# A change to a kernel

A Trainium2 kernel in raw Bass. Each change is traced through the code before it is run; then its result is given, and at the end why.

## The inputs

From the reference program:

~~~python
kernel_name = 'mk_adj_preln_d4_adj_512_2d96b9'
~~~

The reference program's inputs, by name, type and shape:

~~~text
x: float32 [3327, 512]
adj: int32 [3327, 3327]
L0_gnn_W_self: float32 [512, 512]
L0_gnn_b_self: float32 [512]
L0_gnn_W_nb: float32 [512, 512]
L0_gnn_b_nb: float32 [512]
L0_gnn_W_comb: float32 [1024, 512]
L0_gnn_b_comb: float32 [512]
L1_gnn_W: float32 [8, 512, 64]
L1_gnn_a: float32 [8, 128]
L2_gnn_W: float32 [4, 128, 128]
L2_gnn_a: float32 [4, 256]
L3_gnn_W: float32 [512, 512]
L3_gnn_a1: float32 [512]
L3_gnn_a2: float32 [512]
~~~

## The kernel

This version passes the check below. Parts that the changes do not touch are left out, as marked.

~~~python
import concourse.bass as bass
from concourse import mybir
from contextlib import ExitStack
N, D, P = 3327, 512, 128
NT = 26
LAST = N - (NT - 1) * P
NEG = -9000000000000000.0
HEADS = [1, 8, 4, 1]
FP32 = mybir.dt.float32
I32 = mybir.dt.int32
BF16 = mybir.dt.bfloat16
FP16 = mybir.dt.float16
# ... lines 13 to 15 left out
AX = mybir.AxisListType
# ... lines 17 to 21 left out
HALF = 256
# ... lines 23 to 27 left out
SLOTS = [sum(t < n for n in TILES_WITH) for t in range(NT)]
TOTAL = sum(SLOTS)
ORDERS = [[0, 1, 2, 3, 4, 5, 6, 16, 17, 7, 8, 9, 10, 11, 12, 13, 14, 15, 18, 19, 20, 21, 22, 23, 24, 25], [24, 22, 23, 20, 21, 18, 19, 16, 17, 15, 13, 14, 11, 12, 10, 8, 9, 6, 7, 4, 5, 0, 1, 2, 3, 25], [24, 22, 23, 20, 21, 18, 19, 16, 17, 15, 13, 14, 11, 12, 10, 8, 9, 6, 7, 4, 5, 0, 1, 2, 3, 25], [24, 22, 23, 20, 21, 18, 19, 16, 17, 15, 13, 14, 11, 12, 10, 8, 9, 6, 7, 4, 5, 0, 1, 2, 3, 25]]
FIRST = [[sum(SLOTS[t] for t in order[:s]) for s in range(NT + 1)] for order in ORDERS]
NS = 32
# ... lines 33 to 59 left out
    def wait(self):
        if self.n:
            self.e.wait_ge(self.sem, self.n)
# ... lines 63 to 66 left out
def places():
    base, before, held, at = {}, {}, [None] * NS, 0
    for l in range(4):
        for s, t in enumerate(ORDERS[l]):
            if at + SLOTS[t] > NS:
                at = 0
# ... lines 73 to 78 left out
def dense(nc, ctx, g, dr):
    f, WE, st, ident = g["f"], g["WE"], g["small"], g["ident"]
    S = Signals(nc, ctx, "n_")
# ... lines 82 to 84 left out
    WH = f(13312, NT * D).rearrange("p (t o) -> p t o", o=D)
    base = 13312 * 2
    DB, U = f(base, N), f(base + 3328, N)
    ADJ = f(base + 6656, N).bitcast(I32)
    V = f(base + 9984, N)
    PT = f(base + 13312, NT * P).rearrange("p (t i) -> p t i", i=P)
    WDB = f(base + 13312, 4 * P).rearrange("p (k i) -> p k i", i=P)
    assert base + 13312 + NT * P <= g["arena_words"]
    XT, YT, VT, H, HT, BI = (f(base + D * k, D) for k in range(6))
# ... lines 94 to 104 left out
    def sync(e):
        def at(i):
            return bass.ds(nc.s_assert_within(i * P - ((i + 7) >> 5), 0, N - P, skip_runtime_bounds_check_because="i < 26"), P)
        def move(dst, src, **how):
            e.dma_start(dst, src, **how).then_inc(S["moved"], 16)
# ... lines 110 to 123 left out
        for l in range(4):
            NH, F = HEADS[l], D // HEADS[l]
# ... lines 126 to 162 left out
    def tensor(e):
        def product(w, n):
            for k in range(4):
                last = e.matmul(ps[:, 0:n], HT[:, k * P:(k + 1) * P], w(k), start=k == 0, stop=k == 3)
            return last
        for l in range(4):
            NH, F = HEADS[l], D // HEADS[l]
# ... lines 170 to 172 left out
            with e.Fori(0, NT):
                got(e, "tensor_turn")
                for k in range(4):
                    last = e.transpose(ps[:, k * P:(k + 1) * P], H[:, k * P:(k + 1) * P], ident)
                last.then_inc(S["vector_turn"], 1)
# ... lines 178 to 182 left out
                else:
                    product(lambda k: WE[:, l - 1, k, 8:8 + NH], NH).then_inc(S["vector_turn"], 1)
            for h in range(NH):
                if l:
                    for q, (j, n) in enumerate(columns):
                        got(e, "tensor_turn")
                        for k in range(4):
                            last = e.matmul(ps[:, 0:n], WDB[:, k, :], hT[:, k, j:j + n], start=k == 0, stop=k == 3)
                        last.then_inc(S["vector_turn"], 1)
                with e.Fori(0, NT):
                    for c, js in groups:
                        got(e, "tensor_turn")
                        for j, n in js:
                            last = e.transpose(ps[0:n, (j - c) * P:(j - c + 1) * P], U[:, j * P:j * P + n], ident)
                        last.then_inc(S["vector_turn"], 1)
                    got(e, "tensor_turn")
                    for j in range(NT):
                        n = rows(j)
                        last = e.matmul(ps2[:, 0:F], PT[0:n, j, :], WH[0:n, j, h * F:(h + 1) * F], start=j == 0, stop=j == NT - 1)
                    last.then_inc(S["vector_turn"], 1)
    def vector(e):
        def v(instruction):
            step(e, "v_step", instruction)
        def add_rows(l):
# ... lines 207 to 217 left out
            e.tensor_tensor(XT, XT, YT, ALU.add).then_inc(S["sync_turn"], 1)
# ... lines 219 to 221 left out
        for l in range(4):
            NH, F = HEADS[l], D // HEADS[l]
# ... lines 224 to 226 left out
            with e.Fori(0, NT):
# ... lines 228 to 237 left out
                e.tensor_copy(HT, ps).then_inc(S["sync_turn"], 1)
# ... lines 239 to 241 left out
                if l == 0:
                    e.tensor_tensor(YT, ps, BI, ALU.add).then_inc(S["sync_turn"], 1)
                else:
                    e.tensor_copy(st[:, 16:16 + NH], ps[:, 0:NH]).then_inc(S["sync_turn"], 1)
            for h in range(NH):
                if l:
                    got(e, "vector_turn")
                    e.tensor_copy(WDB, WE[:, l - 1, :, h:h + 1].broadcast_to([P, 4, P])).then_inc(S["tensor_turn"], 1)
                    for q, (j, n) in enumerate(columns):
                        got(e, "vector_turn")
                        after = "tensor_turn" if q < len(columns) - 1 else "sync_turn"
                        e.tensor_copy(DB[:, j:j + n], ps[:, 0:n]).then_inc(S[after], 1)
                with e.Fori(0, NT):
# ... lines 255 to 270 left out
                    for c, js in groups:
                        got(e, "vector_turn")
                        full = [j for j, n in js if n == P]
                        last = e.tensor_copy(PT[:, c:c + len(full), :], ps[:, 0:len(full) * P].rearrange("p (t i) -> p t i", i=P))
                        for j, n in js[len(full):]:
                            last = e.tensor_copy(PT[0:n, j, :], ps[0:n, (j - c) * P:(j - c + 1) * P])
                        last.then_inc(S["tensor_turn"], 1)
                    got(e, "vector_turn")
                    e.tensor_scalar(V[:, 0:F], ps2[:, 0:F], st[:, 12:13], None, ALU.mult).then_inc(S["sync_turn"], 1)
        with e.Fori(0, NT):
            add_rows(4)
    def scalar(e):
        for l in range(4):
# ... lines 284 to 289 left out
            for h in range(HEADS[l] if l else 0):
# ... lines 291 to 293 left out
    return dict(sync=sync, tensor=tensor, vector=vector, scalar=scalar)
def edges(nc, ctx, g, dr):
    f, psum = g["f"], g["psum"]
    ident, WE = g["ident"], g["WE"]
    S = Signals(nc, ctx, "s_")
    g["flag_set"] = S["flag"]
    at = [0]
    def take(n, shape=None, dt=None):
        v = f(at[0], n)
        at[0] += n
        if dt is not None:
            v = v.bitcast(dt)
        return v if shape is None else v.rearrange(shape[0], **shape[1])
    by_tile = lambda n: ("p (t c) -> p t c", dict(t=NT))
    X = take(NT * D, ("p (t o) -> p t o", dict(o=D)))
    WLF = [take(4 * WIDE) for _ in range(2)]
    W0 = [w[:, 0:4 * D].rearrange("p (k o) -> p k o", k=4) for w in WLF]
    WL = [w.rearrange("p (k a o) -> p k a o", k=4, a=2) for w in WLF]
    R = take(NT * LROW, by_tile(LROW))
    lists_at = at[0]
    LR = take(NT * LROW, by_tile(LROW))
    IDX, IDP, NID = take(NT * NK, by_tile(NK), U32), take(NT * NK, by_tile(NK), U32), take(NT, None, U32)
    EMPTY = take(NT * NK, by_tile(NK))
    assert at[0] - lists_at >= NSEG * PART // 2
    MARK = [f(lists_at, NSEG * PART // 2).bitcast(FP16)]
    SM = take(2 * NT * 8, ("p (a t h) -> p a t h", dict(a=2, h=8)))
    COUNT, FOUND, DEG, RDEG, CAP = (take(NT) for _ in range(5))
    HS = take(4 * NT, ("p (k t) -> p k t", dict(k=4)))
    B3, ones16 = take(HALF, None, BF16), take(P // 2, None, BF16)
    UPPER = take(P)
    NCL = NK + 1
    CLASS = take(NCL)
    KIND, AHEAD, ONES = take(NCL * NT), take(NCL * NT + 1), take(NCL * NT)
    RANK, RANK8 = take(NT), take(NT * 8, ("p (t c) -> p t c", dict(c=8)))
    RANKI, TILEI, TILEF, ADDR = take(NT, None, I32), take(NT, None, I32), take(NT), take(NT, None, U32)
    PICK, COLUMN, CAND2, tmp16 = take(NSEG * 8, None, U32), take(NSEG * 8), take(NSEG * 8), take(NK)
    START, EIGHT = take(NSEG), take(4, None, FP16)
    ST6, MV = take(NT * 6, ("p (t c) -> p t c", dict(c=6))), take(NT * 2, ("p (t c) -> p t c", dict(c=2)))
    RS, NM, HV, TT = take(NT), take(NT), take(NT), take(NT)
    hsum, mrow, fl, LONE = take(4), take(ROW), take(5), take(NT - 1)
    small = [take(20) for _ in range(2)]
    HH = [take(D) for _ in range(2)]
# ... lines 336 to 341 stand in the diff
    at[0] = ring
    S1, S2, PA, PB = (take(4 * D, ("p (k o) -> p k o", dict(k=4))) for _ in range(4))
    MARK += [take(NSEG * PART // 2, None, FP16) for _ in range(2)]
    RAW2 = take(D)
    ADJ = [take(NSEG * SEG)]
    TO = [WO[0][:, 0:D], WO[1][:, 0:D], take(D), take(D)]
# ... lines 348 to 354 stand in the diff
    XV = [take(2 * D) for _ in range(NX)]
    E = [take(NK * 8) for _ in range(2)]
    most, rden = take(16), take(16)
    Y = [take(D) for _ in range(2)]
    assert at[0] <= g["arena_words"], at[0]
# ... lines 360 to 365 stand in the diff
    first = [(1.7, ("turn", 0))] + [(3.5, ("mix", 0, k)) for k in range(4)] + [(3.5, ("bias", 0))]
    second = [(1.7, ("turn", 1))] + [(3.5, ("mix", 1, k)) for k in range(4)] + [(4.4, ("bias", 1))]
    own_work = [(1.95, ("own", t, part)) for t in range(NT) for part in range(2)]
# ... lines 369 to 374 left out
    JOBS[18].append(("turn", 3))
    BANKS = [("turn", 0), ("mix", 0), ("turn", 1), ("mix", 1), ("turn", 3)]
# ... lines 377 to 391 left out
    SETUP = dict(ident=2, xpad=3, mark=9, eight=10, start=11, id=13, upper=15, mrow=20, ones=21, we=22, ones16=23, classes=24, line=25,
                 sm=26, cap=26 + len(set(SLOTS)))
    def bank(kind, which, k):
        return 4 * BANKS.index((kind, which)) + k
# ... lines 396 to 399 left out
    def start_pieces(e, name, t, dst, src):
        for q, (a, b) in enumerate(pieces(t)):
            e.dma_start(dst(a, b), src(a, b)).then_inc(S[f"{name}_{q}"], 16)
    def wait_gather(e, l, s):
        e.wait_ge(S[f"gather{s % 8}"], 16 * (sum(SLOTS[t] for i in range(l) for t in ORDERS[i][s % 8::8]) + sum(SLOTS[t] for t in ORDERS[l][s % 8:s + 1:8])))
    def wait_used(e, l, s, k):
# ... lines 406 to 408 left out
        elif l < 3:
# ... lines 410 to 428 left out
    def wait_products(e, m):
        if m < NT:
            e.wait_ge(S["own_self"], m + 1)
# ... lines 432 to 439 left out
    def sync(e):
# ... lines 441 to 447 left out
        def load_x(k):
            a, b = GROUPS[k]
            b = min(b, NT - 1)
            e.dma_start(X[:, a:b, :], dr["x"][a * P:b * P, :].rearrange("(t p) o -> p t o", p=P)).then_inc(S[f"x{k}"], 16)
            if k == 2:
                e.wait_ge(S["setup"], SETUP["xpad"])
                t = NT - 1
                start_pieces(e, "xc", t, lambda a, b: X[a:b, t, :], lambda a, b: dr["x"][t * P + a:t * P + b, :])
        def wl(i):
            e.wait_ge(S[("own_nb", "own_self")[i]], NT)
            e.wait_ge(S[f"pw{i}"], 16)
            e.wait_ge(S[f"pw{i + 2}"], 16)
            src = dr["PW"][i + 2].rearrange("p (k a o) -> p k a o", k=4, a=2)
            for a in range(2):
                e.dma_start(WL[i][:, :, a, 0:HALF], src[:, :, a, :]).then_inc(S[f"wl{i}"], 16)
        e.dma_start(g["brow"][0:1, 1, :], dr["b_comb"].rearrange("(a n) -> a n", a=1)).then_inc(S["bcomb"], 16)
        load_adj(0)
        e.dma_start(PA, dr["W_nb"].rearrange("(k p) o -> p k o", p=P)).then_inc(S["pa0"], 16)
        e.dma_start(PB, dr["W_comb"][D:2 * D, :].rearrange("(k p) o -> p k o", p=P)).then_inc(S["pb0"], 16)
        e.dma_start(g["bcol"], dr["b_nb"].rearrange("(k p) -> p k", p=P), allow_slow_non_contiguous=True).then_inc(S["bcol0"], 16)
# ... lines 468 to 470 left out
        e.wait_ge(S["setup"], SETUP["mrow"])
# ... lines 472 to 476 left out
        for t in range(NT + 1):
            if t + 3 < NT:
                load_adj(t + 3)
# ... lines 480 to 494 stand in the diff
        for t0, t1, n in ((0, NT - 1, P), (NT - 1, NT, LAST)):
            e.dma_start(dr["T"][0][t0 * P:t0 * P + (t1 - t0 - 1) * P + n, D:ROW].rearrange("(t p) c -> p t c", p=n),
                        RANK8[0:n, t0:t1, :]).then_inc(S["places"], 16)
        e.wait_ge(S["listed"], 16 * NT)
        e.dma_start(LR, dr["LIST"].rearrange("(p t) c -> p t c", t=NT)).then_inc(S["lists_in"], 16)
        wl(0)
        wl(1)
        for l in range(4):
            if l == 1:
                wait_products(e, 2 * NT - 1)
                e.wait_ge(S["mean"], 1)
                e.wait_ge(S["pw4"], 16)
                e.dma_start(WLF[0][:, 0:4 * D], dr["PW"][4]).then_inc(S["w_end"], 16)
            for s, t in enumerate(ORDERS[l] if l < 3 else []):
                buf = WO[s % 2]
                e.wait_ge(S["row" if l < 2 else "scored_row"], l * NT + s + 1)
# ... lines 511 to 515 left out
            elif l == 2:
                e.wait_ge(S["hsum"], 3)
                e.dma_start(dr["T"][3][N, 0:D].rearrange("(k p) -> p k", p=P), hsum, allow_slow_non_contiguous=True).then_inc(S["mean_out"], 16)
                e.dma_start(dr["T"][3][N:N + 1, D:ROW], mrow[0:1, HALF:HALF + 8]).then_inc(S["mean_out"], 16)
        for k in range(5):
            e.wait_ge(S[f"pw{k}"], 16)
        e.wait_ge(S["pb_out"], 16)
        e.wait_ge(S["out"], 16 * NT)
    def tensor(e):
        def prep_bank(n, fn):
            if n >= 2:
                e.wait_ge(S["bank_out"], n - 1)
# ... lines 528 to 530 left out
        def turn(which):
            src = PA
            e.wait_ge(S["w3" if which == 3 else f"pa{which}"], 16)
            e.wait_ge(S["setup"], SETUP["ident"])
            for k in range(4):
                prep_bank(bank("turn", which, k),
                          lambda to, c: e.transpose(to[:, c * P:(c + 1) * P], src[:, c, k * P:(k + 1) * P], ident))
        def mix(which, k):
            w = (PB, S2)[which]
            e.wait_ge(S["bank_out"], bank("turn", which, 3) + 1)
            e.wait_ge(S[f"pb{which}"], 16)
            prep_bank(bank("mix", which, k),
                      lambda to, c: e.matmul(to, S1[:, c, k * P:(k + 1) * P], w[:, c, :], start=c == 0, stop=c == 3))
        def bias(which):
            w = (PB, S2)[which]
            e.wait_ge(S[f"bcol{which}"], 16)
            e.wait_ge(S[f"pb{which}"], 16)
            for c in range(4):
                last = e.matmul(p_bias[0:1, :], g["bcol"][:, c:c + 1], w[:, c, :], start=which == 0 and c == 0, stop=False)
            last.then_inc(S["bias_mm"], 1)
            if which:
                e.wait_ge(S["bcomb"], 16)
                e.wait_ge(S["setup"], SETUP["ones"])
                e.matmul(p_bias[0:1, :], g["ones"][0:1, 0:1], g["brow"][0:1, 1, :], start=False, stop=True).then_inc(S["bias_sum"], 1)
        def turn_rows(src, n, m):
# ... lines 556 to 558 left out
            for k in range(4):
                last = e.transpose(to[:, k * P:k * P + n], src[0:n, k * P:(k + 1) * P], ident[0:n, 0:n])
            last.then_inc(S["tr"], 1)
        def node_tr(t, m, src=None):
            e.wait_ge(S["h"], m + 1)
            turn_rows((HH[m % 2] if m < NT else H) if src is None else src, rows(t), m)
        def own(t, part):
            n = rows(t)
            if t == 0 and part == 0:
                node_tr(0, 0)
                node_tr(1, 1)
                e.wait_ge(S["bank_out"], bank("mix", 0, 3) + 1)
# ... lines 571 to 574 left out
            for k in (2 * part, 2 * part + 1):
                last = e.matmul(p_own[t % 2][0:n, :], ht_of(t, t)[:, k, 0:n], W0[0][:, k, :], start=k == 0, stop=k == 3)
            if part:
                last.then_inc(S["own_nb"], 1)
            elif t + 2 < NT:
                node_tr(t + 2, t + 2)
        def own_self(s):
            t = ORDERS[0][s]
            n = rows(t)
            if s == 0:
                e.wait_ge(S["bank_out"], bank("mix", 1, 3) + 1)
                e.wait_ge(S["b3"], 3 * 16)
                e.wait_ge(S["setup"], SETUP["ones16"])
# ... lines 588 to 592 left out
            for k in range(4):
                e.matmul(p_own[s % 2][0:n, :], ht_of(t, t)[:, k, 0:n], W0[1][:, k, :], start=k == 0, stop=False)
            e.matmul(p_own[s % 2][0:n, :], ones16[0:3, 0:n], B3[0:3, :], start=False, stop=True).then_inc(S["own_self"], 1)
        def do(job):
            if job[0] == "turn":
                turn(job[1])
            elif job[0] == "mix":
                mix(job[1], job[2])
            elif job[0] == "bias":
# ... lines 602 to 604 left out
        for t in range(NT + 1):
            for job in JOBS[t]:
                do(job)
            if t == NT - 3:
                e.wait_ge(S["kinds"], 1)
                e.wait_ge(S["setup"], SETUP["ones"])
                e.wait_ge(S["bias_row"], 1)
                e.matmul(p_before, UPPER, KIND, start=True, stop=True)
# ... lines 613 to 626 stand in the diff
                    e.wait_ge(S["v_row"], NT)
                else:
                    e.wait_ge(S["scored_row"], m - NT - (1 if l == 0 else 0))
            for a in range(2):
                last = e.matmul(p_wh_of(l, s)[0:n, a, :], ht[:, k, 0:n], WL[l][:, k, a, :], start=k == 0, stop=k == 3)
            if k == 3:
                last.then_inc(S["proj"], 1)
        def scores_of(s):
            t, m = ORDERS[2][s], 3 * NT + s
            n = rows(t)
# ... lines 637 to 642 stand in the diff
            last.then_inc(S["proj"], 1)
        def sums(l, s, n):
            i, of = l * NT + s, units(l, ORDERS[l][s])
            if n == 0:
                if l == 1 and s < 3:
                    e.wait_ge(S["scored_row"], NT)
                    e.wait_ge(S["own_row"], NT)
                else:
                    wait_num_read(e, *(divmod(i - 3, NT) if s >= 3 else (l - 1, NT - 1)))
            e.wait_ge(S["weighed"], units_ahead(l, s) + n + 1)
            e.matmul(p_num[s % 3].rearrange("p (a o) -> p a o", a=2), ident, halves(GB[:, BASE[l, s] + of[n][0], :])[:, :, 0:HALF],
                     start=n == 0, stop=n == len(of) - 1).then_inc(S["summed"], 1)
        def mean(l):
            e.wait_ge(S["hsum"], l + 1)
            for a in range(2):
                for k in range(4):
# ... lines 659 to 664 stand in the diff
                products(0, s, k)
                if s + 1 < NT and k == 1:
# ... lines 667 to 672 stand in the diff
                if 0 <= r - 4 < NT:
                    node_tr(ORDERS[l][r - 4], (l + 1) * NT + r - 4, None if l == 1 else WO[(r - 4) % 2])
                n = len(units(l, ORDERS[l][r - 1])) if r - 1 < NT else 0
                for k in range(max(n, 4)):
                    if k < n:
                        sums(l, r - 1, k)
                    if l == 1 and k < 4 and 0 <= r - 4 < NT:
                        products(l, r - 4, k)
# ... lines 681 to 686 stand in the diff
            e.wait_ge(S["blended"], FIRST[3][s + 1])
            turn_rows(Y[s % 2], n, m)
            e.wait_ge(S["ht"], 4 * (m + 1))
            if s == 0:
                e.wait_ge(S["w_end"], 16)
# ... lines 692 to 695 left out
            for k in range(4):
                last = e.matmul(p_num[s % 3][0:n, :], HT[m % 2][:, k, 0:n], W0[0][:, k, :], start=k == 0, stop=k == 3)
            last.then_inc(S["proj"], 1)
    def scalar(e):
        def turn(which):
            if which == 1:
                e.wait_ge(S["bank_in"], bank("mix", 0, 3) + 1)
            if which == 3:
                e.wait_ge(S["bank_in"], bank("mix", 1, 3) + 1)
            for k in range(4):
                n = bank("turn", which, k)
                e.wait_ge(S["bank_in"], n + 1)
                e.activation(S1[:, k, :], p_prep[n % 2], ACT.Copy).then_inc(S["bank_out"], 1)
        def mix(which, k):
            n = bank("mix", which, k)
            e.wait_ge(S["bank_in"], n + 1)
            e.activation(W0[which][:, k, :], p_prep[n % 2], ACT.Copy).then_inc(S["bank_out"], 1)
        def bias(which):
            if which:
                e.wait_ge(S["bias_sum"], 1)
                e.activation(g["brow"][0:1, 0, :], p_bias[0:1, :], ACT.Copy).then_inc(S["bias_row"], 1)
        def node_h(to, t, m, scale, shift):
# ... lines 718 to 720 left out
            elif m >= 2:
                e.wait_ge(S["tr"], m - 1)
            e.activation(to[0:n, 0:D], X[0:n, t, :], ACT.Relu, bias=shift[0:n, :], scale=scale[0:n, :]).then_inc(S["h"], 1)
# ... lines 724 to 726 left out
        def node_ht(t, m, summed=True):
            n = rows(t)
            ht, src = ht_of(m, t), p_rows[m % 2]
# ... lines 730 to 732 left out
            if not summed:
                e.activation(ht[:, :, 0:n], src.rearrange("p (k i) -> p k i", k=4)[:, :, 0:n], ACT.Copy).then_inc(S["ht"], 4)
                return
            for k in range(4):
                e.activation(ht[:, k, 0:n], src[:, k * P:k * P + n], ACT.Copy, accum_out=HS[:, k, t:t + 1]).then_inc(S["ht"], 1)
        def own(t, part):
# ... lines 739 to 754 left out
            e.activation(TO[t % 4][0:n, :], p_own[t % 2][0:n, :], ACT.Copy).then_inc(S["own_row"], 1)
            e.wait_ge(S["own_row"], t + 1)
            start_pieces(e, f"tout{t % 4}", t, lambda a, b: dr["T"][0][t * P + a:t * P + b, 0:D], lambda a, b: TO[t % 4][a:b, :])
        def own_self(s):
            t = ORDERS[0][s]
            n = rows(t)
            e.wait_ge(S["own_self"], s + 1)
# ... lines 762 to 765 left out
            e.activation(WO[s % 2][0:n, 0:D], p_own[s % 2][0:n, :], ACT.Copy).then_inc(S["v_row"], 1)
            e.wait_ge(S["v_row"], s + 1)
            start_pieces(e, f"vout{s % 2}", t, lambda a, b: dr["XV"][t * P + a:t * P + b, 0:D], lambda a, b: WO[s % 2][a:b, 0:D])
        def mark(t):
# ... lines 770 to 772 left out
            else:
                e.wait_ge(S["setup"], SETUP["mark"])
# ... lines 775 to 778 left out
        for t in range(NT + 1):
            if t + 2 < NT:
                mark(t + 2)
            for job in JOBS[t]:
                if job[0] == "turn":
                    turn(job[1])
                elif job[0] == "mix":
                    mix(job[1], job[2])
                elif job[0] == "bias":
# ... lines 788 to 793 stand in the diff
                return
            w = c * SLOTS[ORDERS[l][s]] * HEADS[l]
            e.wait_ge(S["shifted"], j + 1)
            e.activation(E[j % 2][:, 0:w], E[j % 2][:, 0:w], ACT.Exp).then_inc(S["exp"], 1)
        def wait_row_free(l, s):
            if s >= 2:
                wait_stored(e, l, s - 2)
            elif l:
# ... lines 802 to 804 left out
        def products_out(l, s):
# ... lines 806 to 809 left out
            e.activation(halves(buf)[0:n, :, :], p_wh_of(l, s)[0:n, :, :], ACT.Copy).then_inc(S["row"], 1)
            e.activation(SM[0:n, (l + 1) % 2, t, :], p_wh_of(l, s)[0:n, 1, HALF:HALF + 8], ACT.Copy).then_inc(S["scored_row"], 1)
        def scores_out(s):
# ... lines 813 to 815 left out
            e.activation(SM[0:n, 1, t, :], p_sc[0:n, 8:16], ACT.Copy)
            e.activation(WO[s % 2][0:n, D:ROW], p_sc[0:n, 0:8], ACT.Copy).then_inc(S["scored_row"], 1)
# ... lines 818 to 823 left out
        def squares(l, s):
            m = (l + 1) * NT + s
            e.wait_ge(S["centred"], (l - 1) * NT + s + 1)
            e.activation(SQ, X[:, ORDERS[l][s], :], ACT.Square, bias=small[m % 2][:, 6:7], accum_out=small[m % 2][:, 7:8]).then_inc(S["squared"], 1)
# ... lines 828 to 834 left out
        def mean_row(l):
# ... lines 836 to 838 left out
            else:
                e.wait_ge(S["zero"], 4 * 16)
            for a in range(2):
                last = e.activation(mrow[0:1, a * (HALF + 8):a * (HALF + 8) + HALF], p_t[0:1, a * HALF:(a + 1) * HALF], ACT.Copy)
# ... lines 843 to 855 stand in the diff
            if 0 <= r - 3 < NT:
# ... lines 857 to 862 stand in the diff
                if 0 <= r - 3 < NT:
                    squares(l, r - 3)
                if l == 2 and 0 <= r - 2 < NT:
                    elu(r - 2)
# ... lines 867 to 872 left out
                    node_ht(ORDERS[l][r - 4], (l + 1) * NT + r - 4)
                if r < NT:
                    exp(l, r)
# ... lines 876 to 881 stand in the diff
                exp(3, r - 1)
            if 0 <= r - 2 < NT:
                node_ht(ORDERS[3][r - 2], 4 * NT + r - 2, False)
    def gpsimd(e):
        setup = Steps(e, S["setup"])
        def memset(to, value):
            setup.wait()
            setup(e.memset(to, value))
        def identity_in(to, op):
            memset(to, 0.0 if op == ALU.not_equal else 1.0)
            fill, pattern, mult = (1.0, [[-1, P]], 1) if op == ALU.not_equal else (0.0, [[1, P]], -1)
            setup.wait()
            setup(e.affine_select(out=to, in_=to, compare_op=op, fill=fill, base=0, pattern=pattern, channel_multiplier=mult))
        def iota(to, pattern, base, mult):
            setup.wait()
            setup(e.iota(to, pattern=pattern, base=base, channel_multiplier=mult, allow_small_or_imprecise_dtypes=True))
        identity_in(ident, ALU.not_equal)
        memset(X[96:P, NT - 1, :], 0.0)
# ... lines 900 to 907 left out
        memset(mrow, 0.0)
        memset(mrow[0:1, D:ROW], float(N))
        memset(mrow[32:33, D:ROW], float(N + 1))
# ... lines 911 to 917 stand in the diff
        memset(SM.rearrange("p a t h -> p (a t h)"), 0.0)
        for n in sorted(set(SLOTS), reverse=True):
            memset(CAP[:, SLOTS.index(n):], float(n))
        assert setup.n == SETUP["cap"]
        e.wait_ge(S["bank_in"], bank("turn", 0, 3) + 1)
        e.dma_start(PA, dr["W_self"].rearrange("(k p) o -> p k o", p=P)).then_inc(S["pa1"], 16)
        e.dma_start(S2, dr["W_comb"][0:D, :].rearrange("(k p) o -> p k o", p=P)).then_inc(S["pb1"], 16)
        e.wait_ge(S["bias_mm"], 1)
        e.dma_start(g["bcol"], dr["b_self"].rearrange("(k p) -> p k", p=P), allow_slow_non_contiguous=True).then_inc(S["bcol1"], 16)
# ... lines 927 to 939 left out
        def keep(which):
            src = (W0[0], W0[1], S2, PB, S1)[which]
            e.dma_start(dr["PW"][which], src.rearrange("p k o -> p (k o)")).then_inc(S[f"pw{which}"], 16)
        raw = RAW2.rearrange("p (h o) -> p h o", h=4)
        e.dma_start(raw, dr["W2"].rearrange("h p o -> p h o")).then_inc(S["w2"], 16)
        e.wait_ge(S["bank_in"], bank("turn", 1, 3) + 1)
        e.dma_start(PA, dr["W3"].rearrange("(k p) o -> p k o", p=P)).then_inc(S["w3"], 16)
        e.wait_ge(S["w2"], 16)
        e.wait_ge(S["bank_out"], bank("mix", 0, 3) + 1)
# ... lines 949 to 951 left out
        ham = Steps(e, S["hamilton"])
        for q in range(4):
            for b in range(4):
                c, sign = quarters[q][b]
                dst = PB[:, b, :].rearrange("p (h q o) -> p h q o", h=4, q=4)[:, :, q, :]
                ham(e.tensor_scalar(dst, raw[:, :, c * 32:(c + 1) * 32], float(sign), None, ALU.mult))
        e.wait_ge(S["bank_out"], bank("mix", 1, 3) + 1)
        e.wait_ge(S["bias_mm"], 2)
        for h in range(8):
            e.dma_start(S2[:, :, h * 64:(h + 1) * 64], dr["W1"][h].rearrange("(k p) o -> p k o", p=P)).then_inc(S["w1"], 16)
# ... lines 962 to 964 left out
        e.dma_start(dr["PB"], whole).then_inc(S["pb_out"], 16)
        keep(3)
        e.wait_ge(S["w1"], 8 * 16)
# ... lines 968 to 970 left out
        e.wait_ge(S["bank_out"], bank("turn", 3, 3) + 1)
        keep(4)
        e.wait_ge(S["ranked"], 1)
# ... lines 974 to 977 left out
        def rows_of(l, s):
# ... lines 979 to 981 left out
            for k in range(SLOTS[t]):
                old = BEFORE[l, s, k]
                if old is not None:
                    wait_used(e, *old)
# ... lines 986 to 993 stand in the diff
        e.wait_ge(S["empty_row"], 4 * 16)
        e.wait_ge(S["places"], 32)
        e.wait_ge(S["idx"], 1)
# ... lines 997 to 1007 left out
        for l in (1, 2, 3):
# ... lines 1009 to 1013 left out
            for s in range(NT + lag):
# ... lines 1015 to 1018 left out
                if l == 3 and s >= lag:
                    e.wait_ge(S["y"], s - lag + 1)
                    t = ORDERS[3][s - lag]
                    e.indirect_dma_start(dr["out"], bass.IndirectOffsetOnAxis(ap=NID[:, t:t + 1], axis=0), X[:, t, :], None,
                                         bounds_check=N - 1, oob_is_err=False).then_inc(S["out"], 16)
    def vector(e):
        searched = Steps(e, S["searched"])
        def rsqrt(chain, y, var, hv, t, free, scale=1.0):
            chain.wait()
            chain(e.tensor_scalar(hv, var, -0.5 / 2.25 * scale, -0.5 / 2.25 * 1e-5, ALU.mult, ALU.add))
# ... lines 1029 to 1031 left out
            chain(e.tensor_scalar(y.bitcast(I32), hv.bitcast(I32), -0.5, GUESS, ALU.mult, ALU.add))
# ... lines 1033 to 1037 left out
            chain(e.scalar_tensor_tensor(y, t, 1.5, y, ALU.add, ALU.mult))
# ... lines 1039 to 1043 left out
            chain(e.scalar_tensor_tensor(t, t, 5.0 / 3.0, t, ALU.add, ALU.mult))
            yield
            chain.wait()
            chain(e.scalar_tensor_tensor(y, t, 1.25, y, ALU.add, ALU.mult))
# ... lines 1048 to 1081 left out
        place = Steps(e, S["place_step"])
        def rank():
            kind = KIND.rearrange("p (c t) -> p c t", t=NT)
            e.wait_ge(S["mark"], NT)
            e.wait_ge(S["setup"], SETUP["cap"])
# ... lines 1087 to 1106 left out
            place(e.tensor_reduce(RANK, ahead.rearrange("p (c t) -> p t c", t=NT), AX.X, ALU.add))
# ... lines 1108 to 1110 left out
            e.tensor_copy(RANK8, RANK.unsqueeze(2).broadcast_to([P, NT, 8]))
# ... lines 1112 to 1119 left out
            e.scalar_tensor_tensor(ADDR, RANK, float(NT), TILEF, ALU.mult, ALU.add).then_inc(S["ranked"], 1)
# ... lines 1121 to 1123 left out
        for t in range(NT):
# ... lines 1125 to 1134 left out
            if t == 0:
                e.wait_ge(S["setup"], SETUP["id"])
# ... lines 1137 to 1145 left out
            scan_step(e.tensor_tensor(column, pick, START.unsqueeze(2).broadcast_to([P, NSEG, 8]), ALU.add))
# ... lines 1147 to 1155 left out
            go(rnk, n_rank)
            scan_step.wait()
            scan_step(e.match_replace(CAND2, r[:, 0:8], COLUMN, 0.0))
            go(nrm, 40)
# ... lines 1160 to 1181 stand in the diff
        place(e.tensor_copy(NID, LR[:, :, 17]))
        place(e.tensor_scalar(DEG, LR[:, :, NK], 1.0, None, ALU.max))
        place.wait()
        place(e.tensor_scalar(EMPTY[:, NT - 1, 0:1], lists[:, NT - 1, 0:1], 0.0, float(N + 1), ALU.is_equal, ALU.mult))
        place.wait()
        e.scalar_tensor_tensor(IDX, lists, -1.0, EMPTY, ALU.add, ALU.add).then_inc(S["idx"], 1)
# ... lines 1188 to 1194 left out
        place(e.tensor_reduce(FOUND, EMPTY, AX.X, ALU.add))
# ... lines 1196 to 1198 left out
        place(e.tensor_reduce(fl[:, 0:1], COUNT, AX.X, ALU.max))
        place(e.tensor_reduce(fl[:, 1:2], R[:, :, NK - 1], AX.X, ALU.max))
        place(e.tensor_reduce(fl[:, 2:3], CAP, AX.X, ALU.max))
        place(e.tensor_reduce(fl[:, 3:4], LONE, AX.X, ALU.max))
        place.wait()
        e.tensor_reduce(fl[:, 4:5], fl[:, 0:4], AX.X, ALU.max).then_inc(S["fl"], 1)
        ln, added, soft, blend = (Steps(e, S[n]) for n in ("ln_step", "added", "soft_step", "blended"))
        def norm(l, s):
            m = (l + 1) * NT + s
            st, x = small[m % 2], X[:, ORDERS[l][s], :]
# ... lines 1209 to 1223 left out
        def mean_h(l):
# ... lines 1225 to 1227 left out
            place(e.tensor_reduce(hsum, HS, AX.X, ALU.add))
            place.wait()
            e.tensor_scalar(hsum, hsum, 1.0 / N, None, ALU.mult).then_inc(S["hsum"], 1)
        def own_added(s):
# ... lines 1232 to 1237 left out
            e.scalar_tensor_tensor(X[:, t, :], X[:, t, :], 0.0, xv[:, D:2 * D], ALU.max, ALU.add).then_inc(S["x_new"], 1)
            yield
        own = Steps(e, S["own_step"])
        for r in range(NT + 1):
# ... lines 1242 to 1250 left out
            if r < NT:
# ... lines 1252 to 1255 left out
                e.wait_ge(S["own_self"], r + 1)
# ... lines 1257 to 1271 left out
        def weights_of(l, s):
            j, i, c = SET_OF[l, s]
            n, NH = SLOTS[ORDERS[l][s]], HEADS[l]
            return j, i, c, n, NH, E[j % 2][:, 0:c * n * NH].rearrange("p (c k h) -> p c k h", c=c, h=NH)
        def shifted(l, s):
            t = ORDERS[l][s]
            j, i, c, n, NH, u = weights_of(l, s)
            if i:
                return
            at = HALF if l < 3 else D
# ... lines 1282 to 1285 left out
            if s == 0:
                e.wait_ge(S["scored_row"], l * NT)
# ... lines 1288 to 1298 left out
            e.tensor_tensor(u, u, top.unsqueeze(2).broadcast_to([P, c, n, NH]), ALU.subtract).then_inc(S["shifted"], 1)
            yield
        def normalized(l, s):
            j, i, c, n, NH, u = weights_of(l, s)
# ... lines 1303 to 1312 left out
            e.tensor_tensor(u, u, den.unsqueeze(2).broadcast_to([P, c, n, NH]), ALU.mult).then_inc(S["normalized"], 1)
            yield
        pair = Steps(e, S["pair_step"])
        def weigh(l, s):
            j, i, _, n, NH, us = weights_of(l, s)
# ... lines 1318 to 1325 left out
            for k, size in units(l, ORDERS[l][s]):
# ... lines 1327 to 1329 left out
                else:
# ... lines 1331 to 1335 left out
                    e.tensor_tensor(row(k), row(k), row(k + 1), ALU.add).then_inc(S["weighed"], 1)
                    yield
        def finish(l, s):
# ... lines 1339 to 1344 left out
            if l == 1:
                e.scalar_tensor_tensor(x, num, 1.0, x, ALU.mult, ALU.add, accum_out=total).then_inc(S["x_new"], 1)
# ... lines 1347 to 1353 left out
            e.scalar_tensor_tensor(x, Y[s % 2], -1.0, x, ALU.add, ALU.add, accum_out=total).then_inc(S["x_new"], 1)
# ... lines 1355 to 1376 left out
        for r in range(NT + 4):
# ... lines 1378 to 1384 left out
            if 0 <= r - 1 < NT:
                s = r - 1
                j, i, _, n, NH, us = weights_of(3, s)
# ... lines 1388 to 1401 left out
            if 0 <= r - 3 < NT:
# ... lines 1403 to 1406 left out
                e.tensor_tensor(x, x, p_num[s % 3][0:n, :], ALU.add).then_inc(S["y"], 1)
            go(sh, 5)
    return dict(sync=sync, tensor=tensor, vector=vector, scalar=scalar, gpsimd=gpsimd)
# ... lines 1410 to 1412 left out
def program(nc, ins, out):
    dr = {k: ins[v] for k, v in _W.items()}
    dr.update(x=ins["x"], adj=ins["adj"], out=out)
    with ExitStack() as ctx:
# ... lines 1417 to 1433 left out
        psum = ctx.enter_context(nc.psum_tensor("psum", [P, 8, D], FP32))
        def f(o, n):
            return arena[:, o:o + n]
# ... lines 1437 to 1476 left out
~~~

## The check

Each version is built for the chip and then run in the instruction-level simulator with its race detector on. The run must end, and the outputs must be finite and agree with the reference within bounds. A version can fail by a data race, a semaphore race, a deadlock, NaN or inf, wrong values, a read of memory that it has not written, or a refusal by the build. The simulator fills memory that was never written with NaN and refuses most reads of bytes that still belong to an earlier tile.

## Change 1, to the kernel above

~~~diff
--- before.py
+++ after.py
@@ -336,6 +336,7 @@
     H, SQ = HH
     HT = [take(D, ("p (k i) -> p k i", dict(k=4))) for _ in range(2)]
     WO = [take(WIDE) for _ in range(2)]
+    AW = take(3 * 4 * 16, ("p (l b h) -> p l b h", dict(l=3, b=4)))
     ring = at[0]
     GB = take(NS * WIDE, ("p (n o) -> p n o", dict(o=WIDE)))
     after = at[0]
@@ -348,7 +349,6 @@
     PARTS = [v[0:1, 0:HALF].bitcast(BF16) for v in (KIND, AHEAD, take(HALF))]
     assert at[0] <= after
     at[0] = after
-    AB = [f(after + D * n, D) for n in range(6)]
     ADJ = [take(NSEG * SEG), take(NSEG * SEG), ADJ[0]]
     assert at[0] <= g["arena_words"], at[0]
     at[0] = after
@@ -360,6 +360,7 @@
     p_t, p_small, p_bias = psum[:, 1, :], psum[:, 5, :], psum[:, 7, :]
     p_rows = [psum[:, 1, :], psum[:, 4, :]]
     p_prep, p_own = [psum[:, 5, :], psum[:, 6, :]], [psum[:, 2, :], psum[:, 3, :]]
+    p_turned, p_we = [psum[:, 6, :], psum[:, 7, :]], psum[:, 5, 64:128]
     p_before, p_count = psum[:, 0, 0:NCL * NT], psum[:, 7, 0:NCL * NT]
     p_num = [psum[:, 2, :], psum[:, 3, :], psum[:, 0, :]]
     p_wh, p_sc = [psum[:, 6:8, 0:HALF + 8], psum[:, 2:4, 0:HALF + 8]], psum[:, 5, 0:16]
@@ -480,15 +481,15 @@
             if t in (1, 5):
                 load_x((t + 3) // 4)
         e.wait_ge(S["mark"], NT - 1)
-        for n in range(6):
-            l, s = divmod(n, 2)
-            l, NH = l + 1, HEADS[l + 1]
-            F = D // NH
-            if l < 3:
-                src = dr[f"a{l}"][:, s * F:(s + 1) * F].rearrange("(q h) o -> q h o", q=1)
-            else:
-                src = dr[f"a3{s}"].rearrange("(q h o) -> q h o", q=1, h=1)
-            e.dma_start(AB[n].rearrange("p (h o) -> p h o", h=NH), src.broadcast_to([P, NH, F])).then_inc(S["ab"], 16)
+        e.wait_ge(S["setup"], SETUP["we"])
+        for s in range(2):
+            at, F = 8 - 8 * s, D // HEADS[1]
+            by_head = dr["a1"][:, s * F:(s + 1) * F].rearrange("(b j) o -> j o b", j=2)
+            flat = AW.rearrange("p l b h -> p l (b h)")
+            for j in range(2):
+                e.dma_start(flat[j * F:(j + 1) * F, 0, at + j:at + j + 55:18], by_head[j], allow_slow_non_contiguous=True).then_inc(S["aw"], 16)
+            e.dma_start(flat[:, 1, at:at + 52:17], dr["a2"][:, s * P:(s + 1) * P].rearrange("b o -> o b"), allow_slow_non_contiguous=True).then_inc(S["aw"], 16)
+            e.dma_start(AW[:, 2, :, at], dr[f"a3{s}"].rearrange("(b o) -> o b", b=4), allow_slow_non_contiguous=True).then_inc(S["aw"], 16)
         for a, b in [(0, (NT - 1) * P)] + [((NT - 1) * P + a, (NT - 1) * P + b) for a, b in pieces(NT - 1)]:
             e.dma_start(dr["XV"][a:b, D:2 * D], dr["x"][a:b, :]).then_inc(S["x_kept"], 16)
         e.wait_ge(S["ranked"], 1)
@@ -613,14 +614,44 @@
                 e.matmul(p_count, g["ones"], KIND, start=True, stop=True).then_inc(S["counts"], 1)
         for s in range(NT):
             own_self(s)
+        def score_weights(i):
+            def block(k, b):
+                if i == 2:
+                    return W0[0][:, k, b * P:(b + 1) * P]
+                return WL[i][:, k, b // 2, b % 2 * P:(b % 2 + 1) * P]
+            def fold(k):
+                e.wait_ge(S["wt_out"], 4 * i + k + 1)
+                for b in range(4):
+                    last = e.matmul(p_we[:, 16 * k:16 * k + 16], HT[k % 2][:, b, :], AW[:, i, b, :], start=b == 0, stop=b == 3)
+                last.then_inc(S["folded"], 1)
+            if i:
+                e.wait_ge(S["scored_row"], i * NT)
+                e.wait_ge(S["reduced"], i)
+            else:
+                e.wait_ge(S["ranked"], 1)
+                e.wait_ge(S["bank_out"], bank("turn", 3, 3) + 1)
+                e.wait_ge(S["aw"], 8 * 16)
+            if i < 2:
+                e.wait_ge(S[f"wl{i}"], 32)
+            else:
+                e.wait_ge(S["w_end"], 16)
+            for k in range(4):
+                if k >= 2:
+                    e.wait_ge(S["wt_out"], 4 * i + k - 1)
+                for b in range(4):
+                    last = e.transpose(p_turned[k % 2][:, b * P:(b + 1) * P], block(k, b), ident)
+                last.then_inc(S["wt_in"], 1)
+                if k:
+                    fold(k - 1)
+            fold(3)
         def products(l, s, k):
             t, m = ORDERS[l][s], (l + 1) * NT + s
             n, ht = rows(t), HT[m % 2]
             e.wait_ge(S["ht"], 4 * m + k + 1)
             if k == 0:
                 if s == 0:
-                    e.wait_ge(S[f"wl{l}"], 32)
-                    e.wait_ge(S["we"], 2)
+                    e.wait_ge(S["wt_out"], 4 * l + 4)
+                    e.wait_ge(S["we"], l + 1)
                 if m == NT:
                     e.wait_ge(S["ranked"], 1)
                 elif m == NT + 1:
@@ -637,6 +668,7 @@
             e.wait_ge(S["scored_row"], m - NT)
             if s == 0:
                 e.wait_ge(S["flag"], 1)
+                e.wait_ge(S["reduced"], 3)
             for k in range(4):
                 e.wait_ge(S["ht"], 4 * m + k + 1)
                 last = e.matmul(p_sc[0:n, :], HT[m % 2][:, k, 0:n], WE[:, 2, k, :], start=k == 0, stop=k == 3)
@@ -659,6 +691,7 @@
                     last = e.matmul(p_t[0:1, a * HALF:(a + 1) * HALF], hsum[:, k:k + 1], WL[l][:, k, a, 0:HALF], start=k == 0, stop=k == 3)
             last.then_inc(S["mean"], 1)
             e.wait_ge(S["mrow"], l + 1)
+        score_weights(0)
         node_tr(ORDERS[0][0], NT)
         for s in range(NT):
             for k in range(4):
@@ -667,6 +700,7 @@
                     node_tr(ORDERS[0][s + 1], NT + s + 1)
         e.wait_ge(S["fl"], 1)
         e.matmul(p_small[:, 0:1], g["ones"], fl[:, 4:5], start=True, stop=True).then_inc(S["flag_mm"], 1)
+        score_weights(1)
         mean(0)
         for l in (1, 2):
             for r in range(1, NT + 4):
@@ -681,6 +715,7 @@
                 if l == 2 and 0 <= r - 4 < NT:
                     scores_of(r - 4)
             if l == 1:
+                score_weights(2)
                 mean(1)
         for s, t in enumerate(ORDERS[3]):
             m, n = 4 * NT + s, rows(t)
@@ -788,6 +823,22 @@
                     bias(job[1])
                 else:
                     own(job[1], job[2])
+        def score_weights_out(i):
+            for k in range(4):
+                e.wait_ge(S["wt_in"], 4 * i + k + 1)
+                if k >= 2:
+                    e.wait_ge(S["folded"], 4 * i + k - 1)
+                e.activation(HT[k % 2].rearrange("p k i -> p (k i)"), p_turned[k % 2], ACT.Copy).then_inc(S["wt_out"], 1)
+            e.wait_ge(S["folded"], 4 * i + 4)
+            e.activation(WE[:, i, :, :].rearrange("p k h -> p (k h)"), p_we, ACT.Copy).then_inc(S["reduced"], 1)
+            if i == 2:
+                return
+            e.wait_ge(S["own_self"], NT)
+            e.wait_ge(S[f"pw{i}"], 16)
+            e.wait_ge(S["reduced"], i + 1)
+            for a in range(2):
+                last = e.activation(WL[i][:, :, a, HALF:HALF + 8], WE[:, i, :, 8 * a:8 * a + 8], ACT.Copy)
+            last.then_inc(S["we"], 1)
         def exp(l, s):
             j, i, c = SET_OF[l, s]
             if i:
@@ -843,13 +894,7 @@
             last.then_inc(S["mrow"], 1)
         for s in range(NT):
             own_self(s)
-        for l in range(2):
-            e.wait_ge(S["own_self"], NT)
-            e.wait_ge(S[f"pw{l}"], 16)
-            e.wait_ge(S["reduced"], 2 * (l + 1))
-            for a in range(2):
-                last = e.activation(WL[l][:, :, a, HALF:HALF + 8], WE[:, l, :, 8 * a:8 * a + 8], ACT.Copy)
-            last.then_inc(S["we"], 1)
+        score_weights_out(0)
         for r in range(1, NT + 4):
             if 0 <= r - 2 < NT:
                 node_ht(ORDERS[0][r - 2], NT + r - 2)
@@ -857,6 +902,7 @@
                 products_out(0, r - 3)
             if r - 1 < NT:
                 new_h(0, r - 1)
+        score_weights_out(1)
         mean_row(0)
         for l in (1, 2):
             for r in range(NT + 6):
@@ -876,6 +922,7 @@
                 if 0 <= r - 3 < NT:
                     new_h(l, r - 3)
             if l == 1:
+                score_weights_out(2)
                 mean_row(1)
         for r in range(1, NT + 2):
             if r - 1 < NT:
@@ -911,7 +958,7 @@
         memset(mrow[64:65, HALF:HALF + 8], LOW)
         memset(mrow[96:97, D:ROW], LOW)
         memset(g["ones"], 1.0)
-        memset(WE.rearrange("p l k h -> p (l k h)"), 0.0)
+        memset(AW.rearrange("p l b h -> p (l b h)"), 0.0)
         memset(ones16, 1.0)
         iota(CLASS, [[-1, NCL]], NK, 0)
         memset(ONES, 1.0)
@@ -986,8 +1033,8 @@
                 e.indirect_dma_start(GB[:, BASE[l, s] + k, 0:ROW], None, dr["T"][l],
                                      bass.IndirectOffsetOnAxis(ap=(IDP if l else IDX)[:, t, k:k + 1], axis=0)).then_inc(S[f"gather{s % 8}"], 16)
         e.wait_ge(S["scan"], NT)
-        e.wait_ge(S["reduced"], 6)
-        e.wait_ge(S["pw4"], 16)
+        for k in (2, 3, 4):
+            e.wait_ge(S[f"pw{k}"], 16)
         for t in range(NT - 4, NT):
             wait_out(e, "tout", t)
         e.wait_ge(S["zero"], 4 * 16)
@@ -1160,22 +1207,6 @@
             go(rnk, 4 * n_rank)
             scan_step.wait()
             searched(e.max(r[:, 8:16], CAND2))
-        e.wait_ge(S["ab"], 6 * 16)
-        e.wait_ge(S["bank_out"], bank("turn", 3, 3) + 1)
-        for l in (1, 2, 3):
-            if l == 1:
-                e.wait_ge(S["w1"], 8 * 16)
-            elif l == 2:
-                e.wait_ge(S["hamilton"], 16)
-            NH = HEADS[l]
-            for s in range(2):
-                n = 2 * (l - 1) + s
-                if n:
-                    e.wait_ge(S["reduced"], n)
-                place(e.tensor_tensor(PA, (S2, PB, S1)[l - 1], AB[n].unsqueeze(1).broadcast_to([P, 4, D]), ALU.mult))
-                place.wait()
-                e.tensor_reduce(WE[:, l - 1, :, 8 - 8 * s:8 - 8 * s + NH], PA.rearrange("p k (h o) -> p k h o", h=NH), AX.X,
-                                ALU.add).then_inc(S["reduced"], 1)
         e.wait_ge(S["lists_in"], 16)
         lists = LR[:, :, 0:NK]
         place(e.tensor_scalar(EMPTY, lists, 0.0, float(N + 2), ALU.is_equal, ALU.mult))
~~~

### Trace

1. The diff, in order.
- `AW = take(3 * 4 * 16, ...)`: 192 words before `ring`. `AB` goes.
- `p_turned` = banks 6 and 7. `p_we` = bank 5, columns 64:128.
- sync: six `ab` loads become eight `aw` loads, behind `setup` >= 22.
- tensor: `score_weights(i)` uses `wt_in`, `wt_out`, `folded`, `HT`. `products` waits `wt_out` and `we` >= l+1. `scores_of` waits `reduced` >= 3. Calls come before layer 0, before `mean(0)` and before `mean(1)`.
- scalar: `score_weights_out(i)` replaces the `we` loop.
- gpsimd: memset of `AW` instead of `WE`; before the gathers, `pw2..pw4` instead of `reduced` 6 and `pw4`.
- vector: the multiply-and-reduce block goes.

2. Do the `AW` loads fit their slices? `flat` has 64 columns per layer. For a1, head 2b+j belongs in block b, column 16b+at+2b+j = at+j+18b. The slice `at + j:at + j + 55:18` gives four columns; with at=8, j=1 they are 9, 27, 45, 63. Rows j*64..j*64+63 are that head's features inside a 128-wide block. For a2, head b gives 17b+at, last 59 with end 60. For a3, `AW[:, 2, :, at]` takes four blocks. `by_head[j]` is [64, 4], the others [128, 4]. The old code put s=0 at column 8 and s=1 at 0, as `at` does. Shapes and places agree.

3. Who writes the other `AW` bytes? `memset(AW...)` takes the place of the WE memset, so the step count stays 22 and `SETUP["cap"]` is unchanged. Sync waits for 22 before the first load. Two DMAs of the first layer write disjoint partitions, and s=0 and s=1 write disjoint columns. Increments: 2*(2+1+1) = 8, matching `aw` >= 8*16; only the full total is waited.

4. Is the arithmetic the same? `block(k, b)` is [input, feature]. Its transpose in `HT[k % 2][:, b, :]` is [feature, input], so the matmul with `AW[:, i, b, :]` gives [input, 16], summed over b. That is the old row sum per head. `p_we` is 64 columns, k major, matching `WE[:, i, :, :]`. WE loses its memset, but the copy writes all 64 columns of each layer, zeros included. The four groups in bank 5 follow each other, each finished before the next `start`, so clearing bits does no harm. Transposes are fp32 into fp32 PSUM.

5. The hand-off for i=0. Tensor: transposes k=0 (`wt_in` 1), k=1 (2), then `fold(0)` waits `wt_out` 1. k=2 waits `wt_out` >= 1, as bank 6 was read by copy 0; then `fold(1)` waits 2. k=3 waits 2, `fold(2)` waits 3, `fold(3)` waits 4. Scalar: copy k=2 waits `wt_in` 3 and `folded` 1, because HT[0] is read by `fold(0)`, which is already issued. Copy 3 waits `folded` 2. For i=2, k=3: `wt_out` >= 10 and `folded` >= 10, the same relation. No cycle.

6. Can `score_weights(0)` wait for ever on `wl0`? `wl(0)` needs `own_nb` at NT, issued earlier on tensor, and `pw0`, `pw2`. The last printed sync waits before it are `ranked` and `listed`, which come from work before layer 0. The `own_self` loop on scalar precedes `score_weights_out(0)`, and `new_h(0, 0)` follows it, just as `node_tr(ORDERS[0][0], NT)` follows on tensor. For i=2, `w_end` is issued at the top of sync's l == 1 after `mean` >= 1; `mean(0)` comes after `score_weights(1)` and before `score_weights(2)`. It closes.

7. Banks 6 and 7. At i=0 they were held by `p_prep[1]`, `p_bias` and `p_count`: the wait on `bank_out` of turn 3 covers the first, `bias_row` before the counts covers the second, and `ranked` comes after the vector reads of the third. At i=1 and i=2 `p_wh` may be unread: `scored_row` >= i*NT follows the last copy out, and ScalarE is strict FIFO per the Trainium skill's TensorE page. Afterwards `products` waits `wt_out` 4l+4, so the copies from both banks are complete before `p_wh` is written.

8. HT. Copies for i=1 overwrite operands of layer 0's last products. `wt_in` 5 sits on a transpose issued after them, and the TensorE page states that MATMULs complete in program order. The next `node_ht` comes after scalar's wait `folded` >= 4i+4, so `fold(3)` has read HT[1].

9. Bank 5. At i=0 `p_prep[0]` is covered by `bank_out`. `flag_mm` later writes `p_small` after `we` >= 1, hence after `p_we` was read. At i=1 `score_weights(1)` stands directly behind the `flag_mm` matmul, and `fold(0)` writes bank 5 with waits on `scored_row`, `reduced` 1, `wl1` and `wt_out` 5, but none on `flag`. `scores_of` has `e.wait_ge(S["flag"], 1)` for that same bank. Could the reader of `p_small` meet the fold? The bytes are disjoint (column 0 against 64:128), and data is not cleared by `start`. But the Trainium skill's PSUM page makes two engines in one bank and quadrant a collision at any address. The reading instruction is left out, with its engine and place, so it is not known whether it is ordered. Before the fold come four transposes and a 512-column scalar copy, which would give a waiting one-column read time to finish; that is a distance, not an order. This stays open.

10. Correction of scope in step 9: at i=2 the same bank is written after all of layer 1, where vector results were needed by `sums`; `scores_of` then waits both `flag` and `reduced` 3. Only i=1 is exposed.

11. Gathers into the ring. S1, S2, PA and PB lie under GB. The vector reads of S2, PB and S1 and the writes of PA are removed. What remains is the DMA reads in `keep(2..4)`, closed by the three `pw` waits; PA's last reader, turn 3, ended before `keep(4)` was issued. `scan`, `tout` and `idx` still guard the rest, and `idx` is signalled later on vector than the removed block.

12. WL columns. Scalar writes `HALF:HALF + 8` after `own_self` NT and `pw{i}`, as before, and after its own wait on `reduced` i+1. The transposes read only 0:256, so they do not meet. `w_end` overwrites WLF[0] after `mean` 1, which is past its last reader.

13. Space: 768 bytes more before `ring`; offsets between `ring` and `after` keep their distances. `arena_words`, LROW and NX are left out, so no total can be formed.

14. Weighing. The arithmetic, counts, hand-offs and buffer reuse close. The riskiest new access is the i=1 fold in bank 5 beside the flag read, for which no printed line gives an order; a bank conflict is possible, not shown. The heaviest one that does close is `p_turned` over `p_wh`, by `e.wait_ge(S["scored_row"], i * NT)`. The forecast is a pass, with a race in bank 5 as the chief alternative.

Verdict before the run: it passes the check (chance of passing: 64 in 100).

### Result

The version failed with a data race.

~~~text
PsumBankConflict: PSUM bank conflict (core 0): PE WRITE(psum) and the earlier DVE READ(psum) both use PSUM bank 5, partitions 0-31, and nothing orders them: the earlier instruction is DVE instruction #780 and engine PE is only synchronized with DVE instructions through #777.
Prior Instruction I-7487 : DVE TensorScalarPtr wait:S[s_flag_mm]>=1 out=[dt.int32@flag_set:[[1, 128], [1, 1]]] in=[dt.float32@psum_set+2560:[[4096, 128], [1, 1]], 0.5] op0=AluOpType.is_gt reverse0=False op1=AluOpType.bypass reverse1=False apply_transpose=False is_tensor_scalar_addr=False is_scalar_tensor_tensor=False is_tensor_tensor_scan=False negate_second_output=False  update:S[s_flag]++1
Current Instruction I-2556 :  PE Matmult wait:S[s_wt_out]>=5 out=[dt.float32@psum_set+2624:[[4096, 128], [1, 16]]] in=[dt.float32@arena_set+26849:[[51160, 128], [1, 16]], dt.float32@arena_set+24705:[[51160, 128], [1, 128]]] start_tensor_calc=True stop_tensor_calc=False tile_size=(128, 128) tile_position=(0, 0) 
~~~

## Trying a fix

Step 9 found it. `psum_set+2624` is bank 5, column 64: `fold(0)` at i=1, waiting `s_wt_out` >= 5. `psum_set+2560` is column 0, read by DVE #780, which raises `s_flag`; PE is synchronized only through #777. The new fold needs the `flag` wait.

~~~diff
--- before.py
+++ after.py
@@ -628,4 +628,5 @@
                 e.wait_ge(S["scored_row"], i * NT)
                 e.wait_ge(S["reduced"], i)
+                e.wait_ge(S["flag"], 1)
             else:
                 e.wait_ge(S["ranked"], 1)
~~~

The flag read increments `flag`, so the wait orders every fold at i=1 after it; at i=2 the count already stands. `flag_mm` is issued before the wait, so the read's printed wait can be met. The risk is a deadlock if left-out vector work ahead of #780 needs the second layer's weights, which is unlikely so soon after #777. A later fault could also have been hidden. A pass is likely. Chance of passing: 82 in 100.

The patched version passed the check.

The run confirms that the added wait removes the conflict and that the kernel ends with correct values; the patched version was not run on a chip. The patch cures the fault. Standing ahead of the transposes, the wait gives up their overlap with the flag read, though only `fold(0)` needs it; at i=2 it adds nothing new. The forecast's view of vector work ahead of #780 guessed at left-out lines, but no deadlock occurred.

## Why change 1 failed

Two engines must be ordered on a shared PSUM bank and quadrant, whatever the columns. The rule comes from the Trainium skill's PSUM page and from the message.

Before the change, the next printed tensor write to that bank after the flag matmul was `p_sc` in `scores_of`, behind `e.wait_ge(S["flag"], 1)`.

A chip has the same hazard: the page gives error 1004 and wrong read data if the accesses overlap, disjoint columns included. Whether they overlap is timing, not run.

The trace in hindsight. Step 9 reached the exact pair and then left it open; step 14 turned it into "a bank conflict is possible, not shown". The assumption was that the unseen reader might be ordered. Printed code weighed against that. `flag_mm` is incremented by the matmul directly before `score_weights(1)`, so the read can only come after it. In the failing version the only printed tensor wait on `flag` is in `scores_of`, for this same bank. The fold's four kinds of wait name semaphores raised by scalar or a DMA. A scalar reader placed before copy 5 would have been covered by `wt_out` 5, but the calls printed before `score_weights_out(1)` name no such read.

Step 9's remark about distance, four transposes and a copy, carried no weight: the checker asks for an order, as the step itself says. Its count is also short: `fold(0)` is called at k=1, so eight transposes are issued before it, as step 5 lists. Neither run tests step 10's scope: the message reports the i=1 fold, and in the patched version the wait at i=1 orders the i=2 folds after the read as well. Whether the layer 1 waits alone would order them rests on left-out vector lines.

To carry over. When a change gives a new PSUM result spare columns of a bank, list every access to that bank by another engine in the same quadrants, and look for an order, direct or through other waits, between each such access and the new ones, both before and after. An existing wait such as `flag` before a later writer of the bank shows a semaphore that can order an earlier new writer too, if that writer comes behind the matmul whose result is read.
